# Re-timing of the event schedule in the gated up-projection phase: token sums, weight sums, chain steps and the first units of the down-projection

A Trainium2 kernel in Tile, reviewed for correctness before it was run.

## The reference

~~~python
import numpy as np
import jax
import jax.numpy as jnp
def _softmax(x, axis=-1):
    return jax.nn.softmax(x, axis=axis)
def _gelu(x):
    return jax.nn.gelu(x, approximate=True)
def _silu(x):
    return jax.nn.silu(x)
def _sigmoid(x):
    return jax.nn.sigmoid(x)
def _layernorm(x, axis=-1, eps=1e-05):
    m = jnp.mean(x, axis=axis, keepdims=True)
    v = jnp.var(x, axis=axis, keepdims=True)
    return (x - m) / jnp.sqrt(v + eps)
def _scatter_add(tgt, idx, src, axis=0):
    return tgt.at[idx].add(src)
def _segment_sum(src, seg, n):
    return jax.ops.segment_sum(src, seg, n)
kernel_name = 'mk_recurrent_d1_jaxref_r8_9c4b99'
def setup_inputs(seed: int=0):
    np.random.seed(seed)
    _w = jnp.asarray
    def _L0_attn_setup():
        import jax, jax.numpy as jnp
        import numpy as np
        N_STATE = 64
        SEQ_L = 512
        BATCH, HCH = (16, 64)
        DT_MIN, DT_MAX = (0.001, 0.1)
        def _make_DPLR_HiPPO(N):
            P = np.sqrt(1 + 2 * np.arange(N))
            A = P[:, None] * P[None, :]
            A = np.tril(A) - np.diag(np.arange(N))
            nhippo = -A
            p = 0.5 * np.sqrt(2 * np.arange(1, N + 1) + 1.0)
            q = 2 * p
            S = nhippo + p[:, None] * q[None, :]
            Lambda, V = np.linalg.eig(S)
            Vc = V.conj().T
            p_t = Vc @ p
            q_t = Vc @ q.conj()
            return (Lambda, p_t, q_t, Vc)
        def _ri(z):
            return np.stack([z.real, z.imag], axis=-1).astype(np.float32)
        def _cplx(x_ri):
            return x_ri[..., 0] + 1j * x_ri[..., 1]
        def _s4_kernel(Lambda, p, q, B, Ct, step, L):
            Omega = jnp.exp(-2j * jnp.pi * (jnp.arange(L) / L))
            g = 2.0 / step * ((1.0 - Omega) / (1.0 + Omega))
            c = 2.0 / (1.0 + Omega)
            denom = g[:, None] - Lambda[None, :]
            cauchy = lambda v: (v[None, :] / denom).sum(-1)
            k00 = cauchy(Ct.conj() * B)
            k01 = cauchy(Ct.conj() * p)
            k10 = cauchy(q.conj() * B)
            k11 = cauchy(q.conj() * p)
            at_roots = c * (k00 - k01 * (1.0 / (1.0 + k11)) * k10)
            return jnp.fft.ifft(at_roots, L).real
        key = jax.random.key(seed)
        k_u, k_ct, k_b, k_d, k_ls = jax.random.split(key, 5)
        Lambda, p, q, Vc = _make_DPLR_HiPPO(N_STATE)
        u = jax.random.normal(k_u, (BATCH, HCH, SEQ_L), dtype=jnp.float32)
        Ct_ri = jax.random.normal(k_ct, (1, N_STATE, 2), dtype=jnp.float32) / np.sqrt(N_STATE)
        Bp = jax.random.normal(k_b, (N_STATE, 1), dtype=jnp.float32) / np.sqrt(N_STATE)
        D = jax.random.uniform(k_d, (1,), dtype=jnp.float32)
        log_step = jax.random.uniform(k_ls, (1,), dtype=jnp.float32, minval=np.log(DT_MIN), maxval=np.log(DT_MAX))
        return {'u': u, 'Lambda_ri': jnp.asarray(_ri(Lambda)), 'p_ri': jnp.asarray(_ri(p)), 'q_ri': jnp.asarray(_ri(q)), 'Vc_ri': jnp.asarray(_ri(Vc)), 'Ct_ri': Ct_ri, 'Bp': Bp, 'D': D, 'log_step': log_step}
    _L0_attn_in = _L0_attn_setup()
    def _L0_ffn_setup():
        import jax, jax.numpy as jnp
        import numpy as np
        DIM = 512
        HID = 1376
        R = 16
        SCALING = 32.0 / 16.0
        def _lora_linear(x, w, a, b):
            base = jnp.einsum('bsd,od->bso', x, w)
            low = jnp.einsum('bsr,or->bso', jnp.einsum('bsd,rd->bsr', x, a), b)
            return base + low * SCALING
        key = jax.random.key(seed)
        ks = jax.random.split(key, 10)
        s_in = 1.0 / np.sqrt(DIM)
        s_hid = 1.0 / np.sqrt(HID)
        return {'x': jax.random.normal(ks[0], (4, 256, DIM), jnp.float32), 'w1': jax.random.normal(ks[1], (HID, DIM), jnp.float32) * s_in, 'w3': jax.random.normal(ks[2], (HID, DIM), jnp.float32) * s_in, 'w2': jax.random.normal(ks[3], (DIM, HID), jnp.float32) * s_hid, 'lora_A1': jax.random.normal(ks[4], (R, DIM), jnp.float32) * s_in, 'lora_B1': jax.random.normal(ks[5], (HID, R), jnp.float32) * 0.02, 'lora_A3': jax.random.normal(ks[6], (R, DIM), jnp.float32) * s_in, 'lora_B3': jax.random.normal(ks[7], (HID, R), jnp.float32) * 0.02, 'lora_A2': jax.random.normal(ks[8], (R, HID), jnp.float32) * s_hid, 'lora_B2': jax.random.normal(ks[9], (DIM, R), jnp.float32) * 0.02}
    _L0_ffn_in = _L0_ffn_setup()
    _d = {'L0_attn_u': _L0_attn_in['u'], 'L0_attn_Lambda_ri': _L0_attn_in['Lambda_ri'], 'L0_attn_p_ri': _L0_attn_in['p_ri'], 'L0_attn_q_ri': _L0_attn_in['q_ri'], 'L0_attn_Vc_ri': _L0_attn_in['Vc_ri'], 'L0_attn_Ct_ri': _L0_attn_in['Ct_ri'], 'L0_attn_Bp': _L0_attn_in['Bp'], 'L0_attn_D': _L0_attn_in['D'], 'L0_attn_log_step': _L0_attn_in['log_step'], 'L0_ffn_w1': _L0_ffn_in['w1'], 'L0_ffn_w3': _L0_ffn_in['w3'], 'L0_ffn_w2': _L0_ffn_in['w2'], 'L0_ffn_lora_A1': _L0_ffn_in['lora_A1'], 'L0_ffn_lora_B1': _L0_ffn_in['lora_B1'], 'L0_ffn_lora_A3': _L0_ffn_in['lora_A3'], 'L0_ffn_lora_B3': _L0_ffn_in['lora_B3'], 'L0_ffn_lora_A2': _L0_ffn_in['lora_A2'], 'L0_ffn_lora_B2': _L0_ffn_in['lora_B2']}
    _x0 = _d['L0_attn_u']
    _d['L0_attn_u'] = jax.random.normal(jax.random.fold_in(jax.random.key(seed), 1), (2, 1024, 512), dtype=_x0.dtype)
    del _x0
    return _d
def reference(L0_attn_u, L0_attn_Lambda_ri, L0_attn_p_ri, L0_attn_q_ri, L0_attn_Vc_ri, L0_attn_Ct_ri, L0_attn_Bp, L0_attn_D, L0_attn_log_step, L0_ffn_w1, L0_ffn_w3, L0_ffn_w2, L0_ffn_lora_A1, L0_ffn_lora_B1, L0_ffn_lora_A3, L0_ffn_lora_B3, L0_ffn_lora_A2, L0_ffn_lora_B2):
    def _L0_attn_ref(u, Lambda_ri, p_ri, q_ri, Vc_ri, Ct_ri, Bp, D, log_step):
        import jax, jax.numpy as jnp
        import numpy as np
        N_STATE = 64
        SEQ_L = 512
        BATCH, HCH = (16, 64)
        DT_MIN, DT_MAX = (0.001, 0.1)
        def _make_DPLR_HiPPO(N):
            P = np.sqrt(1 + 2 * np.arange(N))
            A = P[:, None] * P[None, :]
            A = np.tril(A) - np.diag(np.arange(N))
            nhippo = -A
            p = 0.5 * np.sqrt(2 * np.arange(1, N + 1) + 1.0)
            q = 2 * p
            S = nhippo + p[:, None] * q[None, :]
            Lambda, V = np.linalg.eig(S)
            Vc = V.conj().T
            p_t = Vc @ p
            q_t = Vc @ q.conj()
            return (Lambda, p_t, q_t, Vc)
        def _ri(z):
            return np.stack([z.real, z.imag], axis=-1).astype(np.float32)
        def _cplx(x_ri):
            return x_ri[..., 0] + 1j * x_ri[..., 1]
        def _s4_kernel(Lambda, p, q, B, Ct, step, L):
            Omega = jnp.exp(-2j * jnp.pi * (jnp.arange(L) / L))
            g = 2.0 / step * ((1.0 - Omega) / (1.0 + Omega))
            c = 2.0 / (1.0 + Omega)
            denom = g[:, None] - Lambda[None, :]
            cauchy = lambda v: (v[None, :] / denom).sum(-1)
            k00 = cauchy(Ct.conj() * B)
            k01 = cauchy(Ct.conj() * p)
            k10 = cauchy(q.conj() * B)
            k11 = cauchy(q.conj() * p)
            at_roots = c * (k00 - k01 * (1.0 / (1.0 + k11)) * k10)
            return jnp.fft.ifft(at_roots, L).real
        L = u.shape[-1]
        Lambda = _cplx(Lambda_ri)
        p = _cplx(p_ri)
        q = _cplx(q_ri)
        Vc = _cplx(Vc_ri)
        Ct = _cplx(Ct_ri).reshape(-1)
        B = (Vc @ Bp.astype(Vc.dtype)).reshape(-1)
        step = jnp.exp(log_step)[0]
        K = _s4_kernel(Lambda, p, q, B, Ct, step, L).astype(u.dtype)
        n = 2 * L
        y = jnp.fft.irfft(jnp.fft.rfft(u, n=n) * jnp.fft.rfft(K, n=n), n=n)[..., :L]
        return y + D[0] * u
    def _L0_ffn_ref(x, w1, w3, w2, lora_A1, lora_B1, lora_A3, lora_B3, lora_A2, lora_B2):
        import jax, jax.numpy as jnp
        import numpy as np
        DIM = 512
        HID = 1376
        R = 16
        SCALING = 32.0 / 16.0
        def _lora_linear(x, w, a, b):
            base = jnp.einsum('bsd,od->bso', x, w)
            low = jnp.einsum('bsr,or->bso', jnp.einsum('bsd,rd->bsr', x, a), b)
            return base + low * SCALING
        h1 = _lora_linear(x, w1, lora_A1, lora_B1)
        h3 = _lora_linear(x, w3, lora_A3, lora_B3)
        g = jax.nn.silu(h1) * h3
        return _lora_linear(g, w2, lora_A2, lora_B2)
    x = L0_attn_u
    xn = _layernorm(x, axis=-1)
    s = _L0_attn_ref(xn, L0_attn_Lambda_ri, L0_attn_p_ri, L0_attn_q_ri, L0_attn_Vc_ri, L0_attn_Ct_ri, L0_attn_Bp, L0_attn_D, L0_attn_log_step)
    g = _silu(_L0_ffn_ref(xn, L0_ffn_w1, L0_ffn_w3, L0_ffn_w2, L0_ffn_lora_A1, L0_ffn_lora_B1, L0_ffn_lora_A3, L0_ffn_lora_B3, L0_ffn_lora_A2, L0_ffn_lora_B2))
    x = x + s * g
    return x
_drawn_inputs = setup_inputs
def setup_inputs(seed=0):
    import zlib
    import numpy as np
    out = dict(_drawn_inputs(seed))
    spreads = {}
    factors = {'L0_attn_Lambda_ri': 8.0,
     'L0_attn_p_ri': 8.0,
     'L0_attn_q_ri': 8.0,
     'L0_attn_Vc_ri': 8.0,
     'L0_attn_Ct_ri': 8.0,
     'L0_attn_Bp': 8.0,
     'L0_ffn_lora_A1': 3.743,
     'L0_ffn_lora_B1': 3.766,
     'L0_ffn_lora_A3': 2.892,
     'L0_ffn_lora_B3': 2.887,
     'L0_ffn_lora_A2': 2.92,
     'L0_ffn_lora_B2': 2.964}
    for name, (base, spread) in spreads.items():
        noise = np.random.default_rng([zlib.crc32(name.encode()), seed]).standard_normal(out[name].shape)
        drawn = base * np.exp(spread * noise) if base else spread * noise
        out[name] = jnp.asarray(drawn.astype(out[name].dtype))
    for name, factor in factors.items():
        out[name] = (out[name] * factor).astype(out[name].dtype)
    return out
~~~

## The kernel before

This version passed the check below.

Parts that the change does not touch are left out, as marked.

~~~python
import heapq
import itertools
import math
from collections import deque
from contextlib import ExitStack
import concourse.bass as bass
import concourse.tile as tile
from concourse import mybir
from concourse.masks import make_identity, make_upper_triangular
from concourse._compat import with_exitstack
F32 = mybir.dt.float32
I32 = mybir.dt.int32
AF = mybir.ActivationFunctionType
ALU = mybir.AluOpType
P = 128
DIM = 512
NDC = DIM // P
NST = 64
HID = 1376
NHC = (HID + P - 1) // P
R = 16
LORA_SCALE = 32.0 / 16.0
EPS = 1e-5
TB = 512
NTT = TB // P
NPAIR = NHC // 2
LAST = 2 * NPAIR
LASTR = HID - LAST * P
HALF = DIM // 2
JW = 2 * P
LSPLIT = 6 * P
A_AT = {1: 0, 2: 1, 3: 6, 4: 2, 5: 3, 6: 4, 7: 5}
B_AT = {1: 0, 2: 1, 3: 2, 4: 6, 5: 3, 6: 4, 7: 5}
PLACES = ((1, 0), (6, 3), (2, 4), (7, 5), (5, 6), (3, 9), (4, 13))
SOON = ((1, 0), (6, 3), (2, 4), (7, 5), (5, 6), (3, 9), (4, 11))
def newton_rsqrt(nc, pool, v, shape):
    y = pool.tile(shape, F32, tag="rs_y", name="rs_y")
    t = pool.tile(shape, F32, tag="rs_t", name="rs_t")
# ... lines 39 to 46 left out
def exp_neg(nc, pool, x, times):
    magic = 1.5 * 2.0**23
    n = pool.tile([P, 1], F32, tag="ex_n", name="ex_n")
    nx = pool.tile([P, 1], F32, tag="ex_x", name="ex_x")
    r = pool.tile([P, 1], F32, tag="ex_r", name="ex_r")
    p = pool.tile([P, 1], F32, tag="ex_p", name="ex_p")
    two_n = pool.tile([P, 1], I32, tag="ex_2n", name="ex_2n")
# ... lines 54 to 74 left out
    out = pool.tile([P, 1], F32, tag="ex_out", name="ex_out")
# ... lines 76 to 101 left out
):
    nc = tc.nc
    NB = x.shape[0] // TB
    NSB = NB // 2
    NJ = TB // JW
# ... lines 107 to 111 left out
    const = ctx.enter_context(tc.tile_pool(name="const", bufs=1))
    dram = ctx.enter_context(
        tc.tile_pool(name="dram", bufs=1, space=bass.MemoryType.DRAM)
    )
    small = ctx.enter_context(tc.tile_pool(name="small", bufs=2))
    psum = ctx.enter_context(
        tc.tile_pool(name="psum", bufs=1, space=bass.MemoryType.PSUM)
    )
    banks = {"x": 2, "y": 2, "w": 2, "aux": 2}
    def bank(tag):
        return psum.tile([P, 512], F32, tag=tag, name=tag, bufs=banks[tag])
    def aux():
        return bank("aux")
    g_dram = dram.tile([NSB * NJ, P, NHC, 2, JW], F32, name="g_dram")
    b12_dram = dram.tile([P, NSB, 2, TB], F32, name="b12_dram")
    i12_dram = dram.tile([P, 3, TB], F32, name="i12_dram")
    UNITS, HOLD = 2 * NSB * NJ, NSB * NJ
    o_dram = dram.tile([HOLD, 2, P, DIM], F32, name="o_dram")
    ident = const.tile([P, P], F32, name="ident")
    tri = const.tile([P, P], F32, name="tri")
    conv = const.tile([P, DIM + P], F32, name="conv")
    xpool = ctx.enter_context(tc.tile_pool(name="xpool", bufs=1))
    wpool = ctx.enter_context(tc.tile_pool(name="wpool", bufs=2))
    xr = xpool.tile([P, 3, NSB, 2, TB], F32, name="xr")
    tin = ctx.enter_context(ExitStack())
    tinpool = tin.enter_context(tc.tile_pool(name="tinpool", bufs=1, side="right"))
    up = ctx.enter_context(ExitStack())
    upool = up.enter_context(tc.tile_pool(name="upool", bufs=1))
    xt = upool.tile([P, 4, NSB, 2, TB], F32, name="xt")
    t_in = {
        i: tinpool.tile([P, 7, TB], F32, name=f"t_in{i}") for i in (6, 7, 4)
    }
    b12 = [
        upool.tile([P, 2, TB], F32, tag=tag, name=f"b12_{sb}")
        for sb, tag in enumerate(("u3_one", "u3_three"))
    ]
    def value(tag="s"):
        return upool.tile([P, TB], F32, tag=tag, name=tag, bufs={"s": 10, "c": 4}[tag])
    events, now = [], [0.0]
    def at(place, what):
        heapq.heappush(events, (place, next(count), what))
    def after(delay, what):
        at(now[0] + delay, what)
    count = itertools.count()
# ... lines 156 to 164 left out
    def norm_tile(*blocks):
        mv = small.tile([P, len(blocks) * NTT, 2], F32, tag="mv", name="mv")
# ... lines 167 to 169 left out
    def norm_stats(b, tiles):
        for tt in tiles:
            stats = small.tile([P, 6], F32, tag="stats", name="stats")
            nc.vector.bn_stats(stats, x_in[b][tt])
            nc.vector.bn_aggr(norms[b][:, tt, :], stats)
    def act_sums(b, tt):
        if tt == 0:
            sums_of_x[b] = small.tile([P, 3, NTT], F32, tag="act_sums", name="act_sums")
# ... lines 178 to 180 left out
    def act_means(b):
        sums = sums_of_x[b]
        nc.gpsimd.tensor_scalar(sums[:, 1, :], sums[:, 0, :], -1.0 / DIM, None, mult)
        nc.gpsimd.tensor_scalar(norms[b][:, :, 0], sums[:, 0, :], 1.0 / DIM, None, mult)
    def act_squares(b, tt):
        one = slice(tt, tt + 1)
        nc.scalar.activation(
            value("c"),
            x_in[b][tt],
            AF.Square,
            bias=sums_of_x[b][:, 1, one],
            accum_out=sums_of_x[b][:, 2, one],
        )
    def act_variances(b):
        nc.gpsimd.tensor_scalar(
            norms[b][:, :, 1], sums_of_x[b][:, 2, :], 1.0 / DIM, None, mult
        )
    def norm_root(mv, *blocks):
        n = len(blocks) * NTT
        veps = small.tile([P, n], F32, tag="veps", name="veps")
        nc.vector.tensor_scalar(veps, mv[:, :, 1], EPS, None, add)
        rstd = newton_rsqrt(nc, small, veps, [P, n])
        shift = small.tile([P, n], F32, tag="shift", name="shift")
# ... lines 204 to 206 left out
    def normalize(b, on_act=(0, 2)):
        rstd, shift = norms[b]
        for tt, t in enumerate(x_in[b]):
            one = slice(tt, tt + 1)
            if tt in on_act:
                nc.scalar.activation(
                    t, t, AF.Identity, bias=shift[:, one], scale=rstd[:, one]
# ... lines 214 to 216 left out
    def transpose(b, tiles, tag="aux"):
        sb, low = divmod(b, 2)
        for tt in tiles:
            ps = bank(tag)
            for dc in range(NDC):
                nc.tensor.transpose(
                    ps[:, dc * P : (dc + 1) * P],
                    x_in[b][tt][:, dc * P : (dc + 1) * P],
                    ident,
                )
            at_ = slice(tt * P, (tt + 1) * P)
            halves = ps.rearrange("p (c k t) -> p c k t", c=2, k=2)
            if low == 0:
                nc.scalar.copy(xr[:, 0:2, sb, :, at_], halves)
            else:
                nc.scalar.copy(b12[sb][:, :, at_], halves[:, 0])
                nc.scalar.copy(xr[:, 2, sb, :, at_], halves[:, 1])
    def outer_token_sum(sb, name):
        b11, b21, b22 = (xr[:, i, sb] for i in range(3))
        t = [xt[:, i, sb] for i in range(4)]
        one, other = {
            1: (b12[sb], b11),
            2: (t[2], b11),
            3: (b22, b12[sb]),
            4: (b21, t[1]),
        }[name]
        nc.vector.tensor_tensor(t[name - 1], one, other, add if name == 2 else sub)
    def spill():
        for sb in range(NSB):
            nc.sync.dma_start(out=b12_dram[:, sb], in_=b12[sb])
        nc.sync.dma_start(out=i12_dram, in_=xr[:, :, 1, 0, :])
    def inner_token_sum(name, raw):
        src, lo, n = (xr, 0, 3) if raw else (xt, 3, 4)
        to = {i: t[:, lo : lo + n, :] for i, t in t_in.items()}
        b11, b21, b12_, b22 = (src[:, :, s, k, :] for s in range(2) for k in range(2))
        if name == 3:
            nc.vector.tensor_tensor(to[7], b22, b12_, sub)
        elif name == 2:
            nc.vector.tensor_tensor(to[6], to[7], b11, add)
        elif name == 4:
            nc.vector.tensor_tensor(to[4], b21, to[6], sub)
        else:
            nc.vector.tensor_tensor(b12_, b12_, b11, sub)
    def token_operand(i, j):
        n = B_AT[i]
        if j in t_in:
            return t_in[j][:, n, :]
        s, k = {1: (0, 0), 2: (0, 1), 5: (1, 0), 3: (1, 1)}[j]
        return (xr[:, n] if n < 3 else xt[:, n - 3])[:, s, k, :]
    lora = {}
    def lora_tiles():
        lora["d"] = const.tile([P, DIM], F32, tag="lo_d", name="lo_d")
        lora["h"] = const.tile([P, LSPLIT], F32, tag="lo_h", name="lo_h")
    def load_lora(srcs, queue, halves):
        for half in halves:
            lo, hi = ((0, LSPLIT), (LSPLIT, HID))[half]
            for i, (d, h) in enumerate(srcs):
                rows = slice(32 * (len(srcs) * half + i), 32 * (len(srcs) * half + i) + R)
                queue.dma_start(out=lora["d"][rows, :], in_=d)
                queue.dma_start(out=lora["h"][rows, : hi - lo], in_=h[:, lo:hi])
    def lora_factors(group, n, lo, width):
        half = int(lo >= LSPLIT)
        rows = slice(32 * (n * half + group), 32 * (n * half + group) + R)
        lo -= half * LSPLIT
        return lora["d"][rows, :], lora["h"][rows, lo : lo + width]
    def lora_product(ps, v, dc, lo, n, start=True):
        d, h = lora_factors(v, 2, lo, n)
        nc.tensor.matmul(
            ps,
            lhsT=d[:, dc * P : (dc + 1) * P],
            rhs=h,
            start=start,
            stop=True,
            skip_group_check=True,
        )
    def merge(to, ps):
        nc.vector.scalar_tensor_tensor(to, ps, LORA_SCALE, to, mult, add)
    def load_pair(c):
        w = wpool.tile([P, 8, 2, 2, P], F32, tag="w", name="w")
        for v, src in enumerate((w1T, w3T)):
            for half in range(2):
                slot = (1, 2, 0, 3)[2 * v + half]
                rows = src[half * HALF : (half + 1) * HALF, 2 * c * P : 2 * (c + 1) * P]
                nc.sync.dma_start(
                    out=w[:, slot].rearrange("p k m h -> p k (m h)"),
# ... lines 302 to 304 left out
    def merge_pair(c, w, half, tag="aux"):
        ps = [bank(tag), bank(tag)]
        for k in range(2):
            for v in range(2):
                n = slice(k * 2 * P, (k + 1) * 2 * P)
                lora_product(ps[v][:, n], v, 2 * half + k, 2 * c * P, 2 * P, k == 0)
        for v in range(2):
            to = w[:, (1, 2, 0, 3)[2 * v + half]].rearrange("p k m h -> p (k m h)")
            after(1.6 + v, lambda to=to, v=v: merge(to, ps[v]))
    def outer_weight_sums(w, names):
        a21, a11, a12, a22, s1, s2, s3, s4_ = (
            w[:, i].rearrange("p k m h -> p (k m h)") for i in range(8)
        )
        sums = {1: (s1, a21, a22, add), 2: (s2, a22, s3, sub), 3: (s3, a11, a21, sub)}
        sums[4] = (s4_, a12, s2, sub)
        for name in names:
            nc.vector.tensor_tensor(*sums[name])
    def inner_weight_sum(w, s, name):
        a11, a12, a21, a22 = (w[:, 1:, k, m, :] for m in range(2) for k in range(2))
        j = {1: 5, 2: 6, 3: 7, 4: 3}[name]
        s[j] = upool.tile([P, 7, P], F32, tag=f"s{j}", name=f"s{j}")
        first, second, op = {
            1: (a21, a22, add),
            2: (s.get(5), a11, sub),
            3: (a11, a21, sub),
            4: (a12, s.get(6), sub),
        }[name]
        nc.vector.tensor_tensor(s[j], first, second, op)
    def weight_operand(w, s, i, j):
        n = A_AT[i]
        if j in (1, 2, 4):
            k, m = {1: (0, 0), 2: (1, 0), 4: (1, 1)}[j]
            return w[:, 1 + n, k, m, :]
        return s[j][:, n, :]
    def load_last():
        both = const.tile([P, 2, 2 * NDC * LASTR], F32, tag="w2b", name="last")
        w, s = (
            both[:, i].rearrange("p (a b h) -> p a b h", a=n, h=LASTR)
            for i, n in enumerate((2, 4))
        )
        for v, src in enumerate((w1T, w3T)):
            nc.sync.dma_start(
                out=w[:, v], in_=src[:, LAST * P :].rearrange("(dc p) h -> p dc h", p=P)
            )
        return w, s
# ... lines 350 to 361 left out
    def last_sums(w, s):
        a11, a12, a21, a22 = (w[:, v, 2 * k : 2 * k + 2] for v in range(2) for k in range(2))
        nc.gpsimd.tensor_tensor(s[:, 2], a11, a21, sub)
        nc.gpsimd.tensor_tensor(s[:, 1], a22, s[:, 2], sub)
        nc.gpsimd.tensor_tensor(s[:, 0], a21, a22, add)
        nc.gpsimd.tensor_tensor(s[:, 3], a12, s[:, 1], sub)
    w2 = {}
    def load_w2():
        lora_tiles()
        load_lora(((b2T, a2),), nc.sync, (0, 1))
        w2["a"] = wpool.tile([P, 8, DIM], F32, tag="w", name="w2_a")
        w2["b"] = const.tile([P, 3, DIM], F32, tag="w2b", name="w2_b")
# ... lines 374 to 382 left out
    def merge_down(*chunks):
        made = []
        for fc in chunks:
            rows = P if fc < LAST else LASTR
            ps = aux()[:rows, :]
            d, h = lora_factors(0, 1, fc * P, rows)
            nc.tensor.matmul(ps, lhsT=h, rhs=d, start=True, stop=True)
            made.append((w2_chunk(fc), ps))
        for n, m in enumerate(made):
            after(1.6 + n, lambda m=m: merge(*m))
    s4 = {}
    def s4_tile(shape, name):
        return work.tile(shape, F32, name=name, bufs=1)
# ... lines 396 to 415 left out
    def s4_resolvent():
# ... lines 417 to 420 left out
        den = const.tile([P, DIM], F32, tag="lo_d", name="den")
# ... lines 422 to 537 left out
    def s4_matrix():
# ... lines 539 to 580 left out
        yield
    def product(ps, pairs, first):
        for i, (lhsT, rhs) in enumerate(pairs):
            nc.tensor.matmul(
# ... lines 585 to 591 left out
    class Chain:
        def __init__(self, pairs, rows, keep, got, late=0):
            self.pairs, self.rows, self.keep, self.got = pairs, rows, keep, got
            self.late = late
# ... lines 596 to 631 left out
    class Gate:
        def __init__(self, rows, chunk, sb):
            self.rows, self.chunk, self.sb, self.c = rows, chunk, sb, {}
        def put(self, o, c, src=None):
            if o < 20:
                after(1.4, lambda: self.silu(o, c, src))
            else:
                self.c[o] = c
                self.pair_up()
        def silu(self, o, c, src):
            nc.scalar.activation(c, c if src is None else src, AF.Silu)
            self.c[o] = c
# ... lines 644 to 650 left out
    def last_chain(ab, sb):
        a, gate = ab, Gate(LASTR, LAST, sb)
        def pairs(i):
            n = B_AT[i]
            b = xr[:, n, sb] if n < 3 else xt[:, n - 3, sb]
            return [(a[A_AT[i]][:, k, :], b[:, k, :]) for k in range(2)]
        def got(o, c):
            if o < 20:
                gate.put(o, value("c")[:LASTR, :], c)
            else:
                gate.put(o, c)
        return Chain(pairs, LASTR, lambda o: value(), got, 1)
    def pair_chains(c, w, s, order):
        st = {}
        def at(name, o):
            key, n = (name + "_one", o - 11) if o < 20 else (name + "_three", o - 21)
            if key not in st:
                st[key] = upool.tile(
                    [P, 2, TB], F32, tag=key, name=key, bufs=2 if key == "ua_three" else 1
                )
            return st[key][:, n, :]
        def plus(o, to, a, b):
            (nc.vector if o < 20 else nc.gpsimd).tensor_tensor(to, a, b, add)
        def chain(j):
            gate = (
                Gate(P, 2 * c + (j in (5, 4)), int(j in (5, 3))) if j in (2, 5, 3, 4) else None
            )
            early3 = j == 3 and order.index(3) < order.index(5)
            if early3:
                st["early3"] = (gate, {})
            def pairs(i):
                return [(weight_operand(w, s, i, j), token_operand(i, j))]
            def keep(o):
                if j == 1 or j == 7 and o > 20:
                    return at("ua" if j == 1 else "u3", o)
                return value()
            def got(o, m):
                ua = at("ua", o)
                if j == 1:
# ... lines 690 to 695 left out
                elif early3:
                    held = st["early3"][1]
                    held[o] = m
                    if o < 20:
                        held[o] = value("c")
                        nc.scalar.copy(held[o], m)
                else:
                    if j == 5:
                        plus(o, ua, ua, m)
                    t = value("c") if o < 20 else m
                    plus(o, t, ua if j in (2, 3) else at("u3", o), m)
                    gate.put(o, t)
                    if j == 5 and "early3" in st:
                        g3, held = st["early3"]
                        plus(o, held[o], held[o], ua)
                        g3.put(o, held[o])
            return Chain(pairs, P, keep, got)
        return [chain(j) for j in order]
    def conv_product(lhs, x01, sb, tok, tag):
        y, m_ps = bank(tag), bank("w")[:, :P]
        x0, x1, x2, x3 = (lhs[i][:, sb, k, tok] for i in range(2) for k in range(2))
        k = [conv[:, n * P : (n + 1) * P] for n in range(5)]
        def mul(to, x_, by, start=False):
            nc.tensor.matmul(
                to, lhsT=x_, rhs=by, start=start, stop=True, skip_group_check=True
            )
        mul(m_ps, x01[:, sb, tok], k[2], True)
        m = work.tile([P, P], F32, tag="m", name="m", bufs=3)
        nc.scalar.copy(m, m_ps)
        mul(y[:, : 2 * P], x0, conv[:, : 2 * P], True)
        mul(y[:, 2 * P :], x2, conv[:, : 2 * P])
        mul(y[:, 3 * P :], x0, k[3])
# ... lines 728 to 730 left out
        return y, m
    def add_chain(n, ch, places=PLACES):
        made = []
        def step(i):
            if not made:
                made.append(ch())
            made[0].step(i)
        for i, p in places:
            at(7 * n + p, lambda i=i: step(i))
    x_in = {0: load_x(0)}
    warm = const.tile([P, 1], F32, name="warm")
# ... lines 742 to 748 left out
    x_in[1] = load_x(1)
    make_upper_triangular(nc, tri, 1.0, diag=True)
    w_last, s_last = load_last()
    w_pair, s_pair = {0: load_pair(0)}, {c: {} for c in range(NPAIR)}
    x_in[2], x_in[3] = load_x(2), load_x(3)
    w_pair[1] = load_pair(1)
    def keep_warm(ps, n, first=False):
        for i in range(n):
            nc.tensor.matmul(
                ps[:, i % 4 * P : (i % 4 + 1) * P],
                lhsT=ident,
                rhs=ident,
                start=first and i == 0,
                stop=True,
                skip_group_check=True,
            )
    primed = bank("w"), bank("w")
    for ps in primed:
        keep_warm(ps, 12, True)
    ps_last = lora_last()
    mv = norm_tile(0)
# ... lines 770 to 783 left out
    ab_last = last_operands(w_last, s_last)
    def pair_chain(c, n):
        def make():
            if c not in pairs_made:
                pairs_made[c] = pair_chains(c, w_pair[c], s_pair[c], orders[c])
            return pairs_made[c][n]
        return make
    pairs_made, orders = {}, {}
    for c in range(NPAIR):
        orders[c] = (1, 2, 6, 7, 5, 3, 4)
    orders[0] = (1, 2, 3, 6, 7, 5, 4)
    orders[NPAIR - 1] = (1, 2, 6, 7, 4, 5, 3)
    soon = dict(SOON)
    add_chain(
        0,
        lambda: last_chain(ab_last, 0),
        ((1, -11), (2, -8), (7, -2), (6, 1.6), (5, 5.6), (3, 8.6), (4, 11.6)),
    )
    add_chain(
        0,
        pair_chain(0, 0),
        ((1, -4), (2, -1.8), (7, 3.6), (6, 4.6), (5, 7.6), (3, 10.6), (4, 13.6)),
    )
    add_chain(0, pair_chain(0, 1), ((1, 12.5), (2, 14.1), (6, 15), (7, 16), (5, 19), (3, 22.5), (4, 24.5)))
    add_chain(3, lambda: last_chain(ab_last, 1), SOON)
    for n in range(2, 7):
        add_chain(n + 2, pair_chain(0, n), SOON if n < 6 else PLACES)
    for c in range(1, NPAIR):
        for n in range(7):
            hurry = (c, n) in ((NPAIR - 2, 6), (NPAIR - 1, 4))
            add_chain(2 + 7 * c + n, pair_chain(c, n), SOON if hurry else PLACES)
    at(-10, lambda: normalize(1))
    at(-9.9, lambda: last_sums(w_last, s_last))
    at(-9, lambda: merge_pair(0, w_pair[0], 0))
    at(-3.8, lambda: merge_pair(0, w_pair[0], 1))
    for i in range(2):
        at(-6 + i, lambda i=i: transpose(1, range(2 * i, 2 * i + 2), "y"))
    for n, name in enumerate((3, 2, 1)):
        at((-2.3, -1.5, -1)[n], lambda name=name: outer_token_sum(0, name))
        at(-0.6 + 0.3 * n, lambda name=name: outer_weight_sums(w_pair[0], (name,)))
    at(0.4, lambda: outer_token_sum(0, 4))
    at(0.8, lambda: outer_weight_sums(w_pair[0], (4,)))
    for tt in range(NTT):
        at(-6 + 0.8 * tt, lambda tt=tt: norm_stats(2, (tt,)))
        at(-1.4 + 0.1 * tt, lambda tt=tt: act_sums(3, tt))
        at(-0.3 + 0.1 * tt, lambda tt=tt: act_squares(3, tt))
    at(-0.9, lambda: act_means(3))
    at(0.2, lambda: act_variances(3))
    at(6.9, lambda: norm_root(mv_late, 2, 3))
    at(7.3, lambda: normalize(2))
    at(7.4, lambda: normalize(3, (0,)))
    for n, place in enumerate((12.1, 12.8, 13.7, 14.4)):
        b, i = divmod(n, 2)
        at(place, lambda b=b, i=i: transpose(2 + b, range(2 * i, 2 * i + 2)))
    for name, when in ((3, 15.7), (2, 15.9), (1, 17.3), (4, 18.4)):
        at(when, lambda name=name: outer_token_sum(1, name))
    at(19.4, spill)
    for name, when in ((1, 12.7), (2, 13.4), (4, 14), (3, 33.3)):
        at(when, lambda name=name: inner_weight_sum(w_pair[0], s_pair[0], name))
    for name, raw, when in (
        (3, True, 20.3),
        (3, False, 21.5),
        (2, True, 23.4),
        (2, False, 25.4),
        (1, True, 35.6),
        (1, False, 38.2),
        (4, True, 40.6),
        (4, False, 43),
    ):
        at(when, lambda name=name, raw=raw: inner_token_sum(name, raw))
    for c in range(NPAIR):
        t0 = 14 + 49 * c
        def ready(j):
            n = orders[c].index(j)
            return 7 * (n + (2 if c == 0 and n > 1 else 0)) + (0 if c == 0 else t0) + 13.3
        if c + 1 < NPAIR:
            nx = c + 1
            def step(what, *args, nx=nx):
                return lambda: what(nx, w_pair[nx], *args)
            if c > 0:
                at(t0 + 7.5, lambda nx=nx: w_pair.update({nx: load_pair(nx)}))
            t1 = t0 + (24 if c == 0 else 16)
            for half in range(2):
                at(5.7 + 3.2 * half if c == 0 else t1 + 5 * half, step(merge_pair, half))
            for n, name in enumerate((3, 2, 1, 4)):
                at(
                    14.5 + 0.2 * n if c == 0 else t1 + 8.5 + 1.5 * n,
                    lambda nx=nx, name=name: outer_weight_sums(w_pair[nx], (name,)),
                )
            for name, when in (
                (3, ready(7)),
                (1, ready(5)),
                (2, ready(5) + 1),
                (4, max(ready(3), ready(5) + 2)),
            ):
                at(
                    when,
                    lambda nx=nx, name=name: inner_weight_sum(w_pair[nx], s_pair[nx], name),
                )
        else:
            at(t0 + 5, load_w2)
            for n in range(6):
                two = (n, n + 6)[: 2 if n < 5 else 1]
                at(t0 + 16.5 + 2 * n, lambda two=two: merge_down(*two))
    g_in, room = {}, {}
    def flat(t):
        return t.rearrange("p a t -> p (a t)")
    def load_g(grp, chunks):
        if grp % 2 == 0:
            g_in[grp] = [
                t[:, : n * DIM].rearrange("p (c m t) -> p c m t", c=n, m=2)
                for t, n in ((flat(t_in[7]), 6), (room.get("w"), NHC - 6))
                if t is not None
            ]
        elif grp not in g_in:
            g = work.tile([P, NHC, 2, JW], F32, tag="g2", name="g2", bufs=1)
            g_in[grp] = [g[:, :6], g[:, 6:]]
        for lo in chunks:
            rows, hi = (P, lo + 2) if lo < LAST else (LASTR, NHC)
            piece = g_in[grp][lo // 6]
            lo_, hi_ = lo % 6, lo % 6 + hi - lo
            nc.sync.dma_start(out=piece[:rows, lo_:hi_], in_=g_dram[grp, :rows, lo:hi])
    def group_piece(grp, i, sums):
        p, n = g_in[grp][i], (3, 2)[i]
        a11, a12, a21, a22 = (
            p[:, k : k + 2 * n - 1 : 2, m] for m in range(2) for k in range(2)
        )
        s2, s3, s4_ = (sums[:, j] for j in range(3))
        parts = [
            lambda t=t, op=op: nc.vector.tensor_tensor(*t, op)
            for t, op in (
                ((s3, a11, a21), sub),
                ((s2, a22, s3), sub),
                ((a21, a21, a22), add),
                ((s4_, a12, s2), sub),
            )
        ]
        return (a11, a12, a22, a21, s2, s3, s4_), parts
    def operands(grp, pieces):
        return [*zip(*pieces), g_in[grp][1][:LASTR, LAST - 6]]
    def second_tokens():
        b12 = flat(t_in[4])[:, 3 * DIM - HALF : 7 * DIM - HALF].rearrange(
            "p (s k t) -> p s k t", s=NSB, k=2
        )
        nc.sync.dma_start(out=b12, in_=b12_dram)
        room["b12"] = b12
    def second_weights():
        pieces = ((w2["a"], 0, 4), (w2["b"], 4, 1))
        b11, b21, b12, b22 = (
            [
                t[:, k : k + 2 * m - 1 : 2, n * HALF : (n + 1) * HALF]
# ... lines 935 to 963 left out
        room["b"] = [
            [w2_chunk(k + 2 * c)[:, n * HALF : (n + 1) * HALF] for c in range(NPAIR)]
            for n in range(2)
            for k in range(2)
        ]
        room["t"] = [room["b"][2], *([t[:, c] for c in range(NPAIR)] for t in (t2, t3, t4))]
        room["wl"] = [*wl, wld]
    def second_g():
        room["w"] = wpool.tile([P, 8 * DIM], F32, tag="w", name="room")
        room["zi"] = flat(t_in[7])[:, 6 * DIM :]
        load_g(0, [LAST, 6])
    second = {}
    t0 = 14 + 49 * (NPAIR - 1)
    at(t0 + 29.5, second_weights)
    at(t0 + 34.5, lambda: load_g(0, [0, 2, 4]))
    at(t0 + 39.5, second_g)
    at(t0 + 42.5, lambda: load_g(0, [8]))
    while events:
        now[0], _, what = heapq.heappop(events)
        what()
    nc.sync.dma_start(out=xr[:, :, 1, 0, :], in_=i12_dram)
    up.close()
    work = ctx.enter_context(tc.tile_pool(name="work2", bufs=2, reuse_waits="tile"))
    b11, b21, _, b22 = room["b"]
    tw, (wl0, wl1, wld) = room["t"], room["wl"]
    s4_work = itertools.chain.from_iterable(
        f() for f in (s4_resolvent, s4_roots, s4_matrix)
    )
    def silu(to, src):
        nc.scalar.activation(to, src, AF.Silu)
    class Place:
        def __init__(self, u):
            self.u, (grp, j) = u, divmod(u, 2)
            self.sb, jj = divmod(grp, NJ)
            tt = jj * (JW // P) + j
            self.tok, self.cut = slice(tt * P, (tt + 1) * P), slice(j * P, (j + 1) * P)
            self.rows = [bass.ds((2 * self.sb + h) * TB + tt * P, P) for h in range(2)]
        def load_in(self):
            self.xin = [
                work.tile([P, DIM], F32, tag="xin", name="xin", bufs=4) for _ in range(2)
# ... lines 1004 to 1006 left out
        def gates(self):
            self.o = [
                work.tile([P, DIM], F32, tag="o", name="o", bufs=8) for _ in range(2)
            ]
        def conv(self, h, tag):
            return conv_product(lhs[h], x01[h], self.sb, self.tok, tag)
        def set_aside(self, h):
            nc.sync.dma_start(out=o_dram[self.u, h], in_=self.o[h])
        def take_back(self):
            self.gates()
            for h in range(2):
                nc.sync.dma_start(out=self.o[h], in_=o_dram[self.u, h])
        def result(self, h, y, cols=slice(0, DIM), last=False):
            o, (y, m) = self.o[h][:, cols], y
            if cols.stop == DIM:
                late = y[:, HALF:].rearrange("p (n t) -> p n t", n=2)
                nc.vector.tensor_tensor(late, late, m.unsqueeze(1).broadcast_to([P, 2, P]), add)
            nc.vector.tensor_tensor(o, o, y[:, cols], mult)
            (nc.vector if last else nc.gpsimd).tensor_tensor(o, o, self.xin[h][:, cols], add)
            nc.sync.dma_start(out=out[self.rows[h], cols], in_=o)
    def unit(u, read, held=None):
        a11, a12, a22, s1, s2, s3, s4_, gl = read
        pl = Place(u)
        cut, last = pl.cut, u == UNITS - 1
        xb, wb, yb = (bank(tag)[:, :HALF] for tag in ("x", "w", "y"))
        pl.gates()
        o0, o1 = pl.o
        if u >= HOLD:
            pl.load_in()
        lo, hi = slice(0, HALF), slice(HALF, DIM)
        def mul(ps, a, b, start=False, more=()):
            chunks = [t[:, c, cut] for t in a for c in range(t.shape[1])]
            product(ps, list(zip(chunks, b)) + list(more), start)
        def snapshot(name):
            t = work.tile([P, HALF], F32, tag=name, name=name, bufs=2)
            nc.scalar.copy(t, xb)
            return t
        mul(xb, a11, b11, True)
        z1 = snapshot("z1")
        yield
        mul(wb, a12, b21, True, [(gl[:, 0, cut], wl0)])
        nc.vector.tensor_tensor(o0[:, lo], z1, wb, add)
        if held:
            held.result(0, held.conv(0, "aux"))
        yield
        mul(xb, s2, tw[1])
        z2 = snapshot("z2")
        silu(o0[:, lo], o0[:, lo])
        if held:
            held.result(1, held.conv(1, "aux"))
        yield
        mul(yb, s3, tw[2], True, [(gl[:, 1, cut], wl1)])
        yield
        mul(xb, s1, tw[0])
        z4 = snapshot("z4")
        nc.vector.tensor_tensor(o1[:, hi], z4, yb, add)
        p3 = xb, s4_, b22, False, [(gl[:, 0, cut], wl1)]
        p4 = yb, a22, tw[3], False, [(gl[:, 1, cut], wld)]
        if last:
            silu(o1[:, hi], o1[:, hi])
            y = [pl.conv(0, "aux"), pl.conv(1, "aux")]
            pl.result(1, y[1], hi)
            pl.result(0, y[0], lo)
            yield
            mul(*p4)
            nc.vector.tensor_tensor(o1[:, lo], z2, yb, add)
            silu(o1[:, lo], o1[:, lo])
            yield
            mul(*p3)
            pl.result(1, y[1], lo)
            silu(o0[:, hi], xb)
            pl.result(0, y[0], hi, True)
            return
        y0 = pl.conv(0, "aux") if u >= HOLD else None
        yield
        mul(*p3)
        silu(o0[:, hi], xb)
        if u >= HOLD:
            y1 = pl.conv(1, "aux")
# ... lines 1086 to 1089 left out
        mul(*p4)
        nc.vector.tensor_tensor(o1[:, lo], z2, yb, add)
        silu(o1, o1)
        if u >= HOLD:
# ... lines 1094 to 1096 left out
    def sums_room():
        return work.tile([P, 3, NPAIR, JW], F32, tag="s2", name="s2", bufs=2)
    def following(grp):
        sums = sums_room()
        two = [
            group_piece(grp, i, sums[:, :, c]) for i, c in enumerate((slice(3), slice(3, NPAIR)))
        ]
        return operands(grp, [t[0] for t in two]), two[0][1] + two[1][1]
    def run(units, parts=(), s4_steps=0, s4_from=0):
        units, parts = deque(units), deque(parts)
        for n in itertools.count():
# ... lines 1108 to 1112 left out
            if parts:
                parts.popleft()()
            for _ in range(s4_steps if n >= s4_from else 0):
                next(s4_work, None)
        for part in parts:
            part()
    room_ = flat(t_in[4])[:, 5 * HALF :].rearrange("p (n c t) -> p n c t", n=3, c=3)
    two = [group_piece(0, 0, room_), group_piece(0, 1, sums_room()[:, :, 3:])]
    read = operands(0, [t[0] for t in two])
    (s3, s2, s1, s4_), t = zip(two[0][1], two[1][1]), second["t"]
    for part in (*s3, *s2):
        part()
    s4_loads()
    load_g(1, range(0, NHC, 2))
    after_, more = following(1)
    run([unit(0, read), unit(1, read)], [*t[:2], *s1, *s4_, *t[2:], *more], 4, 4)
    second_tokens()
    lhs = [[xr[:, 0], xr[:, 1]], [room["b12"], xr[:, 2]]]
    x01 = [work.tile([P, NSB, TB], F32, name=f"x01_{h}", bufs=1) for h in range(2)]
    token_sums = [
        lambda h=h: nc.vector.tensor_tensor(
            x01[h], lhs[h][0][:, :, 0, :], lhs[h][0][:, :, 1, :], add
        )
        for h in range(2)
    ]
    held = {}
    def hold(u):
        held[u] = Place(u - HOLD)
        held[u].take_back()
    read = after_
    load_g(2, range(0, NHC, 2))
    after_, more = following(2)
    hold(HOLD)
    nothing = [lambda: None]
    run(
        [unit(2, read), unit(3, read)],
        [*nothing * 2, *token_sums, *more],
        8,
    )
    for _ in s4_work:
        pass
    for u in range(HOLD, UNITS):
        grp, j = divmod(u, 2)
        ahead = grp + 1 < UNITS // 2
        if u + 1 < UNITS:
            hold(u + 1)
        held[u].load_in()
        if j == 0:
            read = after_
            if ahead:
                load_g(grp + 1, range(0, NHC, 2))
        more = ()
        if ahead and j == 1:
            after_, more = following(grp + 1)
        run([unit(u, read, held[u])], more)
_OUT = ((2, 1024, 512), "float32")
def _tables():
    import numpy as np
    lp, lc, j = np.arange(P)[:, None], np.arange(NDC)[None, :], np.arange(P)
    l = 4 * lp + lc
    cos, sin = np.cos(np.pi * l / DIM), np.sin(np.pi * l / DIM)
    turn = 2.0 * np.pi * (l[:, :, None] * j % DIM) / DIM
    return {
        "half_row": np.concatenate([cos.T.ravel(), sin.T.ravel()])[None, :].astype(np.float32),
        "half_col": np.stack([cos, sin, cos / DIM, sin / DIM], axis=1).astype(np.float32),
        "dft": np.stack([np.cos(turn), np.sin(turn)], axis=1).astype(np.float32),
    }
def kernel(**inputs):
# ... lines 1181 to 1216 left out
    for name, a in given.items():
        a = np.ascontiguousarray(a)
        arrays[f"in_{name}_dram"] = a
        args.append(
            nc.dram_tensor(
# ... lines 1222 to 1225 left out
    res = nc.dram_tensor(
# ... lines 1227 to 1233 left out
~~~

## The change

The change spreads Vector-engine work so that long additions no longer hold up the small ones that PSUM evacuation waits on. Inner token sums are issued one slot at a time, inner weight sums are split into a four-slot and a three-slot piece, and the outer weight sums of the second pair move to a quieter stretch. A few chain steps, squares and spills are shifted to match. The first two down-projection units issue their last product chunk one step later, so that they need not wait for the final load of `g`.

~~~diff
--- before.py
+++ after.py
@@ -244,12 +244,12 @@
     def spill():
         for sb in range(NSB):
             nc.sync.dma_start(out=b12_dram[:, sb], in_=b12[sb])
         nc.sync.dma_start(out=i12_dram, in_=xr[:, :, 1, 0, :])
-    def inner_token_sum(name, raw):
-        src, lo, n = (xr, 0, 3) if raw else (xt, 3, 4)
-        to = {i: t[:, lo : lo + n, :] for i, t in t_in.items()}
-        b11, b21, b12_, b22 = (src[:, :, s, k, :] for s in range(2) for k in range(2))
+    def inner_token_sum(name, n):
+        to = {i: t[:, n, :] for i, t in t_in.items()}
+        src = xr[:, n] if n < 3 else xt[:, n - 3]
+        b11, b21, b12_, b22 = (src[:, s, k, :] for s in range(2) for k in range(2))
         if name == 3:
             nc.vector.tensor_tensor(to[7], b22, b12_, sub)
         elif name == 2:
             nc.vector.tensor_tensor(to[6], to[7], b11, add)
@@ -328,9 +328,12 @@
             2: (s.get(5), a11, sub),
             3: (a11, a21, sub),
             4: (a12, s.get(6), sub),
         }[name]
-        nc.vector.tensor_tensor(s[j], first, second, op)
+        def piece(n):
+            nc.vector.tensor_tensor(s[j][:, n], first[:, n], second[:, n], op)
+        piece(slice(0, 4))
+        after(0.9, lambda: piece(slice(4, 7)))
     def weight_operand(w, s, i, j):
         n = A_AT[i]
         if j in (1, 2, 4):
             k, m = {1: (0, 0), 2: (1, 0), 4: (1, 1)}[j]
@@ -708,9 +711,9 @@
                     if j == 5 and "early3" in st:
                         g3, held = st["early3"]
                         plus(o, held[o], held[o], ua)
                         g3.put(o, held[o])
-            return Chain(pairs, P, keep, got)
+            return Chain(pairs, P, keep, got, 0.7 if (c, j) == (NPAIR - 1, order[5]) else 0)
         return [chain(j) for j in order]
     def conv_product(lhs, x01, sb, tok, tag):
         y, m_ps = bank(tag), bank("w")[:, :P]
         x0, x1, x2, x3 = (lhs[i][:, sb, k, tok] for i in range(2) for k in range(2))
@@ -801,18 +804,21 @@
     )
     add_chain(
         0,
         pair_chain(0, 0),
-        ((1, -4), (2, -1.8), (7, 3.6), (6, 4.6), (5, 7.6), (3, 10.6), (4, 13.6)),
+        ((1, -4.5), (2, -2.5), (7, 3.6), (6, 4.6), (5, 7.6), (3, 10.6), (4, 13.6)),
     )
     add_chain(0, pair_chain(0, 1), ((1, 12.5), (2, 14.1), (6, 15), (7, 16), (5, 19), (3, 22.5), (4, 24.5)))
     add_chain(3, lambda: last_chain(ab_last, 1), SOON)
     for n in range(2, 7):
         add_chain(n + 2, pair_chain(0, n), SOON if n < 6 else PLACES)
     for c in range(1, NPAIR):
         for n in range(7):
             hurry = (c, n) in ((NPAIR - 2, 6), (NPAIR - 1, 4))
-            add_chain(2 + 7 * c + n, pair_chain(c, n), SOON if hurry else PLACES)
+            places = SOON if hurry else PLACES
+            if (c, n) == (NPAIR - 1, 5):
+                places = (*PLACES[:-1], (4, 13.5))
+            add_chain(2 + 7 * c + n, pair_chain(c, n), places)
     at(-10, lambda: normalize(1))
     at(-9.9, lambda: last_sums(w_last, s_last))
     at(-9, lambda: merge_pair(0, w_pair[0], 0))
     at(-3.8, lambda: merge_pair(0, w_pair[0], 1))
@@ -825,33 +831,25 @@
     at(0.8, lambda: outer_weight_sums(w_pair[0], (4,)))
     for tt in range(NTT):
         at(-6 + 0.8 * tt, lambda tt=tt: norm_stats(2, (tt,)))
         at(-1.4 + 0.1 * tt, lambda tt=tt: act_sums(3, tt))
-        at(-0.3 + 0.1 * tt, lambda tt=tt: act_squares(3, tt))
+        at((-0.3, -0.2, 1.7, 1.8)[tt], lambda tt=tt: act_squares(3, tt))
     at(-0.9, lambda: act_means(3))
-    at(0.2, lambda: act_variances(3))
+    at(1.9, lambda: act_variances(3))
     at(6.9, lambda: norm_root(mv_late, 2, 3))
     at(7.3, lambda: normalize(2))
     at(7.4, lambda: normalize(3, (0,)))
     for n, place in enumerate((12.1, 12.8, 13.7, 14.4)):
         b, i = divmod(n, 2)
         at(place, lambda b=b, i=i: transpose(2 + b, range(2 * i, 2 * i + 2)))
-    for name, when in ((3, 15.7), (2, 15.9), (1, 17.3), (4, 18.4)):
+    for name, when in ((3, 15.7), (2, 15.9), (1, 21.2), (4, 21.4)):
         at(when, lambda name=name: outer_token_sum(1, name))
-    at(19.4, spill)
+    at(22.5, spill)
     for name, when in ((1, 12.7), (2, 13.4), (4, 14), (3, 33.3)):
         at(when, lambda name=name: inner_weight_sum(w_pair[0], s_pair[0], name))
-    for name, raw, when in (
-        (3, True, 20.3),
-        (3, False, 21.5),
-        (2, True, 23.4),
-        (2, False, 25.4),
-        (1, True, 35.6),
-        (1, False, 38.2),
-        (4, True, 40.6),
-        (4, False, 43),
-    ):
-        at(when, lambda name=name, raw=raw: inner_token_sum(name, raw))
+    for name, when, apart in ((3, 21.6, 0.9), (2, 26, 0.9), (1, 36, 1.1), (4, 43.5, 1.3)):
+        for n in range(7):
+            at(when + apart * n, lambda name=name, n=n: inner_token_sum(name, n))
     for c in range(NPAIR):
         t0 = 14 + 49 * c
         def ready(j):
             n = orders[c].index(j)
@@ -866,16 +864,16 @@
             for half in range(2):
                 at(5.7 + 3.2 * half if c == 0 else t1 + 5 * half, step(merge_pair, half))
             for n, name in enumerate((3, 2, 1, 4)):
                 at(
-                    14.5 + 0.2 * n if c == 0 else t1 + 8.5 + 1.5 * n,
+                    52 + 2 * n if c == 0 else t1 + 8.5 + 1.5 * n,
                     lambda nx=nx, name=name: outer_weight_sums(w_pair[nx], (name,)),
                 )
             for name, when in (
                 (3, ready(7)),
                 (1, ready(5)),
-                (2, ready(5) + 1),
-                (4, max(ready(3), ready(5) + 2)),
+                (2, ready(5) + 4),
+                (4, max(ready(3), ready(5) + 8)),
             ):
                 at(
                     when,
                     lambda nx=nx, name=name: inner_weight_sum(w_pair[nx], s_pair[nx], name),
@@ -1023,9 +1021,9 @@
                 nc.vector.tensor_tensor(late, late, m.unsqueeze(1).broadcast_to([P, 2, P]), add)
             nc.vector.tensor_tensor(o, o, y[:, cols], mult)
             (nc.vector if last else nc.gpsimd).tensor_tensor(o, o, self.xin[h][:, cols], add)
             nc.sync.dma_start(out=out[self.rows[h], cols], in_=o)
-    def unit(u, read, held=None):
+    def unit(u, read, held=None, wait=False):
         a11, a12, a22, s1, s2, s3, s4_, gl = read
         pl = Place(u)
         cut, last = pl.cut, u == UNITS - 1
         xb, wb, yb = (bank(tag)[:, :HALF] for tag in ("x", "w", "y"))
@@ -1040,9 +1038,16 @@
         def snapshot(name):
             t = work.tile([P, HALF], F32, tag=name, name=name, bufs=2)
             nc.scalar.copy(t, xb)
             return t
-        mul(xb, a11, b11, True)
+        if wait:
+            pairs = [t[:, c, cut] for t in a11 for c in range(t.shape[1])]
+            pairs = list(zip(pairs, b11))
+            product(xb, pairs[:-1], True)
+            yield
+            product(xb, pairs[-1:], False)
+        else:
+            mul(xb, a11, b11, True)
         z1 = snapshot("z1")
         yield
         mul(wb, a12, b21, True, [(gl[:, 0, cut], wl0)])
         nc.vector.tensor_tensor(o0[:, lo], z1, wb, add)
@@ -1124,9 +1129,9 @@
         part()
     s4_loads()
     load_g(1, range(0, NHC, 2))
     after_, more = following(1)
-    run([unit(0, read), unit(1, read)], [*t[:2], *s1, *s4_, *t[2:], *more], 4, 4)
+    run([unit(u, read, wait=True) for u in range(2)], [*t[:2], *s1, *s4_, *t[2:], *more], 4, 5)
     second_tokens()
     lhs = [[xr[:, 0], xr[:, 1]], [room["b12"], xr[:, 2]]]
     x01 = [work.tile([P, NSB, TB], F32, name=f"x01_{h}", bufs=1) for h in range(2)]
     token_sums = [
~~~

## The check

The check is the build for the chip, then a run in the instruction-level simulator with its race detector on. The run must end, and the outputs must be finite and agree with the reference within bounds. The ways it can end:

A. it passes
B. a data race: two accesses to the same memory (SBUF, PSUM or DRAM) that nothing orders, a PSUM bank conflict among them
C. a semaphore race: a wait that different increments can meet, or an increment or clear that is not ordered with a wait and can change what the wait sees
D. deadlock or hang: instructions wait on each other for ever, whether the build finds the cycle, the simulator stops, or the run times out
E. NaN or inf turns up in an output or on the way
F. wrong values: finite, but they differ from the reference by more than the check allows
G. a read of memory that was never written or still holds another tile's data, or an access out of bounds
H. the build refuses the kernel: no space, an operand or instruction that the hardware rules do not allow, or a check of the builder such as low-precision accumulation
I. the chip stops the program with an error

## The review, before the run

The event heap fixes the program order, and Tile orders accesses by that order. A consumer with an earlier place than its producer therefore gets no dependency on it and reads whatever is there. So the question is whether each place still follows its producers.

**Second pair's weights (least trusted).** For `c == 0` the outer sums of `w_pair[1]` move from `14.5 + 0.2 * n` to `52 + 2 * n` over names (3, 2, 1, 4). So s3 is written at 52, s2 at 54, s1 at 56 and s4 at 58.

The first inner sum of that pair is `(3, ready(7))`. With `orders[0] = (1, 2, 3, 6, 7, 5, 4)`, 7 has index 4, so ready is 7·(4+2)+13.3 = 55.3.

`inner_weight_sum` reads `w[:, 1:, k, m, :]`, which is slots 1 to 7: a11, a12, a22, s1, s2, s3, s4.
- `piece(slice(0, 4))` at 55.3 reads slot 4 (s1), written only at 56.
- The second piece, at 56.2, reads slot 7 (s4), written only at 58.

`w_pair[1]` is the second of two `wpool` buffers. `load_pair` fills only slots 0 to 3, and no shown code uses that storage earlier. Both reads meet memory that was never written, which the simulator fills with NaN. `s7[:, 3]` and `s7[:, 6]` feed steps 5 and 3 of the j=7 chain. Later pairs are safe: their sums end at t0+29 and ready(7) is t0+34.3.

**First pair's LoRA merge.** `merge_pair(0, w_pair[0], 1)` runs at -3.8, and `after(1.6 + v, ...)` merges slot 2 (a12) at -2.2. Chain (0,0) step 2 reads `w[:, 1 + A_AT[2]]`, also slot 2. Its place moves from -1.8 to -2.5, ahead of the merge. If the hidden `Chain.step` emits its matmul at once, that product lacks the LoRA term. The scaled factors make that term larger than the base product, so this alone would give wrong finite values. Step 1 reads slot 1, merged at -7.4, and is safe.

**Inner token sums.** Name 3 runs 21.6–27.0, name 2 26–31.4, name 1 36–42.6 and name 4 43.5–51.3. Each slot of `to[6]` follows its slot of `to[7]`. Late outer sums at 21.2 and 21.4 precede their inner reads at 24.3 and 27.0. Consumers j=6, 7, 5 and 4 start at 35, 42, 49 and 56. Safe.

**In-place b12_ update.** It begins at 36. The last raw readers are `last_chain(ab_last, 1)`, ending at 32, name 3, ending at 27.0, and `spill` at 22.5. Safe.

**b12 storage.** It shares tags `u3_one` and `u3_three`. The j=7 chain that first needs u3 starts at 42, after the spill. Safe.

**Other inner weight sums.** In pair 0, s5 pieces fall at 12.7/13.6, s6 at 13.4/14.3 and s3 at 14.0/14.9. Each dependent piece follows its source. In pair 1, s5 is at 62.3/63.2, s6 at 66.3/67.2 and s3 at 70.3/71.2, before use at 77 or later. Old s-tiles have had their last read by then, so no slot cycle appears.

**Statistics.** Squares end at 1.8, variances run at 1.9, and `norm_root` runs at 6.9. Safe.

**Split product in `unit`.** The first call starts the group and the second passes `False`. Per the Trainium skill's "PSUM — Partial Sum Buffer", a matmul without the first flag adds where the bit is set, so the sum is unchanged. The extra yield only lets preparatory parts run earlier relative to their readers. Safe.

**Space, dtypes, banks.** No tile is added or enlarged, and slices stay within seven slots. The changed step order does not visibly hold a bank in a cycle.

The unwritten read bites before any comparison of values. The remaining doubt is whether it is reported as the read itself or as the NaN it yields.

A 3%, B 2%, C 1%, D 3%, E 33%, F 12%, G 44%, H 1%, I 1%.

Forecast: G

## The result

The version read memory that it had not written, or went out of bounds.

~~~text
RuntimeError: Attempt to read data for sbuf tensor w_147 (id: 29) accessed memory that's partially uninitialized
~~~

## The repair

A later version passed the same check. Against the failing version:

~~~diff
--- before.py
+++ after.py
@@ -799,19 +799,19 @@
     soon = dict(SOON)
     add_chain(
         0,
         lambda: last_chain(ab_last, 0),
         ((1, -11), (2, -8), (7, -2), (6, 1.6), (5, 5.6), (3, 8.6), (4, 11.6)),
     )
     add_chain(
         0,
         pair_chain(0, 0),
-        ((1, -4.5), (2, -2.5), (7, 3.6), (6, 4.6), (5, 7.6), (3, 10.6), (4, 13.6)),
+        ((1, -4), (2, -1.8), (7, 3.6), (6, 4.6), (5, 7.6), (3, 10.6), (4, 13.6)),
     )
     add_chain(0, pair_chain(0, 1), ((1, 12.5), (2, 14.1), (6, 15), (7, 16), (5, 19), (3, 22.5), (4, 24.5)))
     add_chain(3, lambda: last_chain(ab_last, 1), SOON)
     for n in range(2, 7):
         add_chain(n + 2, pair_chain(0, n), SOON if n < 6 else PLACES)
     for c in range(1, NPAIR):
         for n in range(7):
             hurry = (c, n) in ((NPAIR - 2, 6), (NPAIR - 1, 4))
             places = SOON if hurry else PLACES
@@ -859,19 +859,19 @@
             def step(what, *args, nx=nx):
                 return lambda: what(nx, w_pair[nx], *args)
             if c > 0:
                 at(t0 + 7.5, lambda nx=nx: w_pair.update({nx: load_pair(nx)}))
             t1 = t0 + (24 if c == 0 else 16)
             for half in range(2):
                 at(5.7 + 3.2 * half if c == 0 else t1 + 5 * half, step(merge_pair, half))
             for n, name in enumerate((3, 2, 1, 4)):
                 at(
-                    52 + 2 * n if c == 0 else t1 + 8.5 + 1.5 * n,
+                    47.5 + 1.8 * n if c == 0 else t1 + 8.5 + 1.5 * n,
                     lambda nx=nx, name=name: outer_weight_sums(w_pair[nx], (name,)),
                 )
             for name, when in (
                 (3, ready(7)),
                 (1, ready(5)),
                 (2, ready(5) + 4),
                 (4, max(ready(3), ready(5) + 8)),
             ):
                 at(
~~~

## Which parts matter

Each of these was run through the same check:

- only the part of the repair at lines 808 to 808 (from `((1, -4.5), (2, -2.5), (7, 3.6), (6, 4.6), (5, 7.6), (3, 10.6), (4, 13`) of the failing version: read memory that it had not written, or went out of bounds, as before
- only the part of the repair at lines 868 to 868 (from `52 + 2 * n if c == 0 else t1 + 8.5 + 1.5 * n,`) of the failing version: gave wrong values ("output 0 (2, 1024, 512): relative error 1.224e-01 (under 2e-2 is asked for); farthest at (0, 244, 213): -13.176390647888184 for -27.50168228149414")

## Why

There are two independent faults, both of them changed places in the event heap. The heap pops by place, so places fix the code order. A reader placed before its writer gets no dependency on that write.

**The fault behind the message.** For the second pair the change issues the outer weight sums at `52 + 2 * n` over the names `(3, 2, 1, 4)`:

- s3 (slot 6) at 52
- s2 (slot 5) at 54
- s1 (slot 4) at 56
- s4 (slot 7) at 58

The first reader outside these four sums is the inner sum `(3, ready(7))`. In `orders[0] = (1, 2, 3, 6, 7, 5, 4)`, 7 has index 4, so `ready` gives 7·(4+2) + 13.3 = 55.3.

`inner_weight_sum` views `w[:, 1:, k, m, :]`. At 55.3 `piece(slice(0, 4))` reads slots 1 to 4, and slot 4 is written only at 56. At 56.2 the second piece reads slots 5 to 7, and slot 7 is written only at 58.

`load_pair` fills slots 0 to 3 alone. So in each piece some bytes are written and some are not, which fits "partially uninitialized" on a tensor named `w_147`. Before the change these sums ran at 14.5 to 15.1, long before 55.3.

**The fault hidden behind it.** `merge_pair(0, w_pair[0], 1)` runs at -3.8, and `after(1.6 + v, ...)` puts the merge of slot 2 (`v` = 0) at -2.2. Step 2 of the first pair's first chain reads `w[:, 1 + n, k, m, :]` with `A_AT[2]` = 1, which is slot 2. Its place moved from -1.8 to -2.5, ahead of the merge. Slot 2 already holds the loaded base weight, so no unwritten read is reported; the product merely lacks the LoRA term.

**What the repair does.**

- The line with `47.5 + 1.8 * n` puts the four sums at 47.5, 49.3, 51.1 and 52.9, all before 55.3. This removes the unwritten read and is a real cure: the values now exist when they are read.
- The line with `(1, -4), (2, -1.8)` puts step 2 back after the merge at -2.2. It has nothing to do with the tool's message.

The runs decide this. With only the chain line repaired, the unwritten read remained as before. With only the sums line repaired, it was gone and the output was wrong, with relative error 1.224e-01. Both lines are needed to pass.

The rest of the change stands unaltered in the passing version, so none of it fails this check: the per-slot token sums, the split weight sums, the late argument of `Chain`, the later spill and the split product in `unit`.

**Not settled.**

- The message does not say which slot was read, nor which pair `w_147` is. The arithmetic points to the second pair and slot 4.
- `Chain.step` is left out, so that it issues its product at once is inferred from the wrong values.
- The repair restores step 1 and step 2 together. That step 1 at -4.5 is harmless (slot 1 is merged at -7.4) was not run separately.

## On a chip

By the code, yes: each piece of the inner sum is issued before one of the sums it reads, so a chip would subtract with whatever those SBUF bytes held and carry it into the j = 7 chain, with nothing shown that would raise an error. The early chain step would likewise give a product without its LoRA term. This rests on the code alone; no skill page is relied on for what unwritten SBUF holds.

## The review in hindsight

The review was right, and the deciding step was to put numbers on both ends of one moved producer: "So s3 is written at 52, s2 at 54, s1 at 56 and s4 at 58" against "ready is 7·(4+2)+13.3 = 55.3". It then mapped slots to names, so that the two pieces could be seen to read slots 4 and 7 too early. It also noted that `load_pair` fills only slots 0 to 3.

It found the second fault the same way, with step 2 at -2.5 ahead of the merge at -2.2, and said that this alone would give wrong finite values. The run with only the sums line repaired gave that result. It marked the dependence on the hidden `Chain.step` as a condition.

The token sums, spill, statistics and split product that it cleared stand unchanged in the passing version.

## What to carry to other kernels

Where a table of places fixes program order, a moved entry needs its place compared with every producer and consumer, computed as numbers, including delays added by helpers such as `after`. When one operation is split into slices, compare each slice with the writer of exactly the slots it reads. The simulator can report a read placed before the first write, but a read placed before an update in place of loaded data can give wrong values with no such report, so clearing the first message does not show that the schedule is right.
